# A change to a kernel

A Trainium2 kernel in raw Bass. Each change is traced through the code before it is run; then its result is given, and at the end why.

## The inputs

From the reference program:

~~~python
kernel_name = 'mk_prb_d4_jaxref_r8_529f4b'
~~~

The reference program's inputs, by name, type and shape:

~~~text
L0_attn_x: float32 [2, 1024, 128]
L0_attn_Wq: float32 [8, 128, 128]
L0_attn_bq: float32 [8, 128]
L0_attn_Wk: float32 [8, 128, 128]
L0_attn_bk: float32 [8, 128]
L0_attn_Wv: float32 [8, 128, 128]
L0_attn_bv: float32 [8, 128]
L0_attn_Wo: float32 [8, 128, 128]
L0_attn_bo: float32 [8, 128]
L0_attn_ln1_s: float32 [8, 128]
L0_attn_ln1_b: float32 [8, 128]
L0_attn_Wf1: float32 [8, 128, 512]
L0_attn_bf1: float32 [8, 512]
L0_attn_Wf2: float32 [8, 512, 128]
L0_attn_bf2: float32 [8, 128]
L0_attn_ln2_s: float32 [8, 128]
L0_attn_ln2_b: float32 [8, 128]
L0_ffn_in_proj_w: float32 [384, 128]
L0_ffn_in_proj_b: float32 [384]
L0_ffn_out_proj_w: float32 [128, 128]
L0_ffn_out_proj_b: float32 [128]
L0_ffn_ln1_g: float32 [128]
L0_ffn_ln1_b: float32 [128]
L0_ffn_ln2_g: float32 [128]
L0_ffn_ln2_b: float32 [128]
L0_ffn_w_group: float32 [128, 4]
L0_ffn_b_group: float32 [4]
L0_ffn_w_expert: float32 [4, 128, 2]
L0_ffn_b_expert: float32 [4, 2]
L0_ffn_w1: float32 [8, 128, 256]
L0_ffn_b1: float32 [8, 256]
L0_ffn_w2: float32 [8, 256, 128]
L0_ffn_b2: float32 [8, 128]
L1_attn_Wq: float32 [128, 128]
L1_attn_Wk: float32 [128, 128]
L1_attn_Wv: float32 [128, 128]
L1_attn_Wf: float32 [128, 256]
L1_attn_g_norm_w: float32 [32]
L1_attn_Wo: float32 [128, 128]
L1_ffn_gate_w: float32 [8, 128]
L1_ffn_W1: float32 [8, 128, 128]
L1_ffn_b1: float32 [8, 128]
L1_ffn_W2: float32 [8, 128, 128]
L1_ffn_b2: float32 [8, 128]
L2_attn_W_in: float32 [128, 512]
L2_attn_conv_w: float32 [256, 1, 4]
L2_attn_conv_b: float32 [256]
L2_attn_W_x: float32 [256, 33]
L2_attn_W_dt: float32 [1, 256]
L2_attn_b_dt: float32 [256]
L2_attn_A_log: float32 [256, 16]
L2_attn_D_param: float32 [256]
L2_attn_W_out: float32 [256, 128]
L2_ffn_gate_w: float32 [14, 128]
L2_ffn_w1: float32 [14, 128, 256]
L2_ffn_b1: float32 [14, 256]
L2_ffn_w2: float32 [14, 256, 128]
L2_ffn_b2: float32 [14, 128]
L3_attn_Wq: float32 [128, 128]
L3_attn_bq: float32 [128]
L3_attn_Wk: float32 [128, 128]
L3_attn_bk: float32 [128]
L3_attn_Wv: float32 [128, 128]
L3_attn_bv: float32 [128]
L3_attn_Wo: float32 [128, 128]
L3_attn_bo: float32 [128]
L3_ffn_w_gate: float32 [352, 128]
L3_ffn_w_up: float32 [352, 128]
L3_ffn_w_down: float32 [128, 352]
~~~

## The kernel

This version passes the check below. Parts that the changes do not touch are left out, as marked.

~~~python
from contextlib import ExitStack, contextmanager
import concourse.bass as bass
from concourse import mybir
F32 = mybir.dt.float32
BF16 = mybir.dt.bfloat16
ALU = mybir.AluOpType
ACT = mybir.ActivationFunctionType
AX = mybir.AxisListType
P = 128
D = 128
HALVES = 2
T = 1024
N = HALVES * T
BANK = 512
BOTH = range(HALVES)
# ... lines 16 to 23 left out
        first = self.base + len(self.lead)
# ... lines 25 to 32 left out
class Core:
    def __init__(self, nc, ctx):
        self.nc, self.ctx, self.taken = nc, ctx, []
# ... lines 36 to 39 left out
        self.at = [0, 0, 0, 0]
        self.quad = [ctx.enter_context(nc.psum_tensor(f"quad{h}", [P, 2 * T], F32)) for h in BOTH]
        self.slot = [[self.quad[h][:, k * T:(k + 1) * T] for k in range(2)] for h in BOTH]
# ... lines 43 to 47 left out
        self.ident = self.sb("ident", [P, P])
# ... lines 49 to 52 left out
    def sb(self, name, shape, dt=F32, ctx=None):
        return (ctx or self.ctx).enter_context(self.nc.sbuf_tensor(name, shape, dt))
    def sem(self, name):
        self.taken.append(self.nc.alloc_semaphore(name))
        return self.taken[-1]
# ... lines 58 to 66 left out
        self.at = [s.end for s in steps]
# ... lines 68 to 76 left out
def norms_pe(core, pe, items, S, ready=None):
    nc, (spe, sact, sdve, _) = core.nc, S
# ... lines 79 to 86 left out
    nc, (spe, sact, sdve, _) = core.nc, S
# ... lines 88 to 92 left out
        nc.scalar.activation(core.sq[h], core.slot[h][s[1]], ACT.Ln, bias=core.eps[eps][:, :]).then_inc(core.act_done[h], 1)
    for h, src, s, i, pre in items:
        act.wait_ge(core.act_done[h], sact.value(pre + "log", i))
        nc.scalar.activation(core.sq[h], core.sq[h], ACT.Exp, scale=-0.5).then_inc(core.act_done[h], 1)
def norm_pe(core, pe, streams, src, s, S, ready=None):
# ... lines 98 to 100 left out
def norm_dve(core, dve, h, out, s, S, i=0, pre=""):
    nc, (spe, sact, sdve, _) = core.nc, S
    dve.wait_ge(core.act_done[h], sact.value(pre + "rstd", i))
    nc.vector.tensor_tensor(out, core.slot[h][s[0]], core.sq[h], ALU.mult).then_inc(core.dve_done[h], 1)
def start(core, x_in):
    nc = core.nc
    S = spe, sact, sdve, spool = core.begin("centre var", "square log rstd", "scaled",
# ... lines 108 to 111 left out
        def _(sp):
            sp.dma_start(core.x[:, :], x_in).then_inc(x_landed, 16)
# ... lines 114 to 129 left out
        def _(pe):
            pe.wait_ge(x_landed, 16)
            pe.wait_ge(core.pool_done[1], spool.value("centre_w"))
            norm_pe(core, pe, BOTH, lambda h: half(core.x, h), (0, 1), S)
        @block.scalar
        def _(act):
            norm_act(core, act, BOTH, 1e-5, (0, 1), S)
        @block.vector
        def _(dve):
            for h in BOTH:
                norm_dve(core, dve, h, half(core.xn, h), (0, 1), S)
def residual_norm(core):
    nc = core.nc
    S = spe, sact, sdve, spool = core.begin("centre var", "square log rstd", "scaled", "")
    with nc.Block() as block:
        @block.tensor
        def _(pe):
            norm_pe(core, pe, BOTH, lambda h: half(core.x, h), (0, 1), S)
        @block.scalar
        def _(act):
            norm_act(core, act, BOTH, 1e-5, (0, 1), S)
        @block.vector
        def _(dve):
            for h in BOTH:
                norm_dve(core, dve, h, half(core.xn, h), (0, 1), S)
# ... lines 155 to 160 left out
        self.slot = [[core.slot[s // 2][s % 2][:, k * TS:(k + 1) * TS] for k in range(2)] for s in EVERY]
# ... lines 162 to 165 left out
def linear_blocks(core, w_att, w_f1, w_f2, cols):
# ... lines 167 to 174 left out
    S = spe, sact, sdve, spool = [Steps(0, text, B) for text in (
# ... lines 176 to 180 left out
        core.sem(n) for n in ("att_landed", "f1_landed", "f2_landed", "cols_landed", "cols_ready"))
    with ExitStack() as ctx:
        sb = lambda name, shape, dt=F32: core.sb(name, shape, dt, ctx)
# ... lines 184 to 192 left out
        sums = per_stream("sums", 2)
        totals = per_stream("totals", 2)
        def segments(engine, segment, enter=None, leave=None):
            fixed = lambda i: lambda c: col[:, i, c:c + 1]
            now, ahead = (lambda c: near[:, 0, c:c + 1]), (lambda c: near[:, 1, c:c + 1])
# ... lines 198 to 209 left out
        with nc.Block() as block:
# ... lines 211 to 282 left out
            def _(dve):
# ... lines 284 to 287 left out
                def segment(att, i, ca, net, j, cn):
# ... lines 289 to 295 left out
                    for s in att:
                        dve.wait_ge(done[s], sdve.value("Q", i))
                        dve.wait_ge(st.pe_done[s], spe.value("v", i))
                        nc.vector.scalar_tensor_tensor(out=mk[s][:, :], in0=st.slot[s][0], scalar=ca(BV), in1=k[s][:, :],
                                                       op0=ALU.add, op1=ALU.mult, accum_out=sums[s][:, 1:2]).then_inc(done[s], 1)
                    for s in att:
                        dve.wait_ge(done[s], sdve.value("kv", i))
                    for s in att:
                        nc.vector.tensor_tensor(totals[s][:, :], sums[att[0]][:, :], sums[att[1]][:, :], ALU.add).then_inc(done[s], 1)
                    for s in att:
# ... lines 306 to 308 left out
                        nc.vector.reciprocal(mk[s][:, :], mk[s][:, :]).then_inc(done[s], 1)
# ... lines 310 to 326 left out
                def enter(i):
                    nc.vector.tensor_copy(near[:, :, :], col[:, bass.ds(i, 2), :]).then_inc(cols_ready, 1)
# ... lines 329 to 336 left out
            def _(pool):
                done = st.pool_done
                for s in EVERY:
                    pool.wait_ge(st.dve_done[s], sdve.value("n2affine", B - 1))
                    x = core.x[:, s * TS:(s + 1) * TS]
                    nc.gpsimd.tensor_tensor(x, x, cur[s][:, :], ALU.add).then_inc(done[s], 1)
HEADS, HD = 16, 8
GROUPS, GH = 4, 4
KT = T // P
# ... lines 346 to 358 stand in the diff
        wv = sb("wv", [P, D])
        col = sb("colqk", [P, 2])
        vb = sb("vb", [P, D])
        full = [[sb(f"full{h}{i}", [P, T]) for i in range(2)] for h in BOTH]
# ... lines 363 to 374 stand in the diff
                sp.dma_start(col[:, :], cols).then_inc(att_w, 16)
                sp.dma_start(wv[:, :], w_v).then_inc(att_w, 16)
                sp.dma_start(vb[:, :], v_bias.partition_broadcast(P)).then_inc(att_w, 16)
                for h in BOTH:
                    for i, (dram, parts, n) in enumerate(((q_dram, Q_PARTS, "q"), (k_dram, K_PARTS, "k"))):
                        sp.wait_ge(core.dve_done[h], sdve.value(f"{n}2"))
                        rows = dram[h].rearrange("g j (t d) x -> t (g j) d x", d=HD)
                        for t, p in enumerate(parts):
                            sp.dma_start(rows[t], part[h][i][p][:, :]).then_inc(stacked, 16)
                    sp.wait_ge(core.dve_done[h], sdve.value("v"))
                    for g in range(GROUPS):
                        sp.dma_start(v_dram[h, g], v[h][:, :, g * GH * HD:(g + 1) * GH * HD]).then_inc(stacked, 16)
                sp.wait_ge(stacked, HALVES * (2 * TERMS + GROUPS) * 16)
            @block.tensor
            def _(pe):
                pe.wait_ge(att_w, 64)
# ... lines 391 to 394 left out
                for h in BOTH:
                    x = half(core.xn, h)
                    pe.wait_ge(core.act_done[h], sact.value("q"))
                    for t in range(KT):
# ... lines 399 to 402 left out
            def _(act):
                act.wait_ge(att_w, 64)
                for h in BOTH:
                    for i, n in enumerate("qk"):
                        act.wait_ge(core.pe_done[h], spe.value(n))
                        nc.scalar.activation(full[h][i][:, :], core.slot[h][i][:, :], ACT.Identity,
                                             bias=col[:, i:i + 1]).then_inc(core.act_done[h], 1)
            @block.vector
            def _(dve):
                dve.wait_ge(att_w, 64)
                for h in BOTH:
                    done = core.dve_done[h]
                    for i, n in enumerate("qk"):
# ... lines 416 to 420 left out
                            nc.vector.tensor_tensor(f[:, :], f[:, :], p[m][:, :], ALU.subtract).then_inc(done, 1)
                            dve.wait_ge(done, sdve.value(f"{n}r{m}"))
                            nc.vector.tensor_copy(p[m + 1][:, :], f[:, :]).then_inc(done, 1)
                    dve.wait_ge(core.pe_done[h], spe.value("v"))
# ... lines 425 to 623 stand in the diff
    out_w, cols_landed = core.sem("out_w"), core.sem("out_cols")
    with ExitStack() as ctx:
        sb = lambda name, shape, dt=F32: core.sb(name, shape, dt, ctx)
        w = sb("wout", [P, GROUPS, D])
        col = sb("colout", [P, 3])
        res = [sb(f"res{h}", [P, T]) for h in BOTH]
        with nc.Block() as block:
            @block.sync
            def _(sp):
                sp.dma_start(col[:, :], cols).then_inc(cols_landed, 16)
                sp.wait_ge(core.pool_done[1], spool.value("w_zero"))
                for j in range(GH):
                    sp.dma_start(w[32 * j:32 * j + HD, :, :], w_out[j]).then_inc(out_w, 16)
            @block.gpsimd
            def _(pool):
                for h in BOTH:
                    if h:
                        pool.wait_ge(core.pool_done[0], spool.value("w_zero"))
                    nc.gpsimd.memset(w[:, :, :], 0.0).then_inc(core.pool_done[h], 1)
            @block.tensor
            def _(pe):
                pe.wait_ge(out_w, GH * 16)
                for h in BOTH:
                    product(nc, core.slot[h][0], [(w[:, g, :], mixed[h][:, g, :]) for g in range(GROUPS)]).then_inc(core.pe_done[h], 1)
                norm_pe(core, pe, BOTH, lambda h: res[h][:, :], (0, 1), S,
                        ready=lambda h: pe.wait_ge(core.dve_done[h], sdve.value("res")))
            @block.scalar
            def _(act):
                norm_act(core, act, BOTH, 1e-5, (0, 1), S)
# ... lines 653 to 663 left out
TILES = N // P
def chained(eng, chained_steps, base=0):
    count = [base]
    def link(ins):
        count[0] += 1
        ins.then_inc(chained_steps, 1)
        eng.wait_ge(chained_steps, count[0])
# ... lines 671 to 684 left out
        self.load, self.store, self.gpsimd, self.logits, self.rest, self.scalar, self.vector, self.logits_copied = (
            programs[n] for n in ("load", "store", "gpsimd", "logits", "rest", "scalar", "vector", "logits_copied"))
def route(core, ctx, name, src, w_router, b_router, kind, E, comb_dram, cap=None):
    nc = core.nc
    EP = 8 if E <= 8 else 16
    R = w_router.shape[1]
    BLOCKS = TILES * EP // P
    w_landed, b_landed, set_up, logits_ready = (core.sem(f"{name}_{n}") for n in ("w_landed", "b_landed", "set_up", "logits_ready"))
    steps, shifted, exps_ready = (core.sem(f"{name}_{n}") for n in ("steps", "shifted", "exps_ready"))
    counted, counts_ready, comb_ready, turned, turned_copied, stored = (
        core.sem(f"{name}_{n}") for n in ("counted", "counts_ready", "comb_ready", "turned", "turned_copied", "stored"))
    sb = lambda n, shape, dt=F32: core.sb(f"{name}_{n}", shape, dt, ctx)
# ... lines 697 to 703 left out
    top, least, total, scale = (sb(n, [P, TILES]) for n in ("top", "least", "total", "scale"))
    pairs = [sb(f"pairs{i}", [P, TILES, 4]) for i in range(4)]
    load = sb("load", [P, EP])
# ... lines 707 to 712 left out
    def store(sp):
        sp.wait_ge(turned_copied, 1)
        rows = comb_dram.rearrange("e (b t p) -> b t e p", b=BLOCKS, p=P)
# ... lines 716 to 741 left out
    def vector(dve):
# ... lines 743 to 750 left out
        if kind == "groups":
            G = R - E
            group, expert = logits[:, :, 0:G], logits[:, :, G:R]
            first, second = (expert.rearrange("p t (g e) -> p t g e", e=2)[:, :, :, e] for e in range(2))
# ... lines 755 to 805 left out
    return Route(load=load_router, store=store, gpsimd=gpsimd, logits=find_logits, rest=rest, scalar=scalar, vector=vector,
                 logits_copied=steps)
def experts(core, name, src, w1, w2, b2, comb_dram, func, router):
# ... lines 809 to 813 left out
    hidden_ready, hidden_read, weighted, summed = (core.sem(f"{name}_{n}") for n in ("hidden_ready", "hidden_read", "weighted", "summed"))
    with ExitStack() as ctx:
        sb = lambda n, shape, dt=F32: core.sb(f"{name}_{n}", shape, dt, ctx)
# ... lines 817 to 822 left out
        ring = core.slot[0]
# ... lines 824 to 846 left out
            def _(pool):
                routing.gpsimd(pool)
# ... lines 849 to 914 left out
def layer_0_output(core, cols, x1):
    nc = core.nc
    S = spe, sact, sdve, spool = core.begin("centre var", "square log rstd", "res scaled affine join", "")
# ... lines 918 to 923 left out
            def _(sp):
                sp.dma_start(col[:, :], cols).then_inc(landed, 16)
            @block.tensor
            def _(pe):
                pe.wait_ge(core.dve_done[0], sdve.value("res"))
                pe.wait_ge(core.dve_done[1], sdve.value("res"))
                norm_pe(core, pe, BOTH, lambda h: res[h][:, :], (0, 1), S)
            @block.scalar
            def _(act):
                norm_act(core, act, BOTH, 1e-5, (0, 1), S)
# ... lines 934 to 946 left out
CHUNK = 64
CH = T // CHUNK
# ... lines 949 to 951 left out
    sb = lambda n, shape: core.sb(n, shape, F32, ctx)
# ... lines 953 to 955 left out
        "after": sb("m_after", [P, P]),
        "first": sb("m_first", [P, P]),
        "ends": sb("m_ends", [P, 2]),
        "heads": sb("m_heads", [P, P]),
# ... lines 960 to 963 left out
        def _(sp):
            for to, w in loads:
                sp.dma_start(to, w).then_inc(landed, 16)
            sp.wait_ge(landed, 16 * len(loads))
# ... lines 968 to 985 left out
def slot_attention_half(core, half_no, wt, wq, m, out):
    nc = core.nc
    GT = KT
    name = f"g{half_no}"
    sem = lambda n: core.sem(f"{name}_{n}")
    raw_ready, raw_copied = sem("raw_ready"), sem("raw_copied")
    with ExitStack() as ctx:
        sb = lambda n, shape, dt=F32: core.sb(f"{name}_{n}", shape, dt, ctx)
        raw = sb("raw", [P, GT, 512])
# ... lines 995 to 1000 left out
        qt = sb("qt", [P, T])
        kt = sb("kt", [P, GH4, T])
# ... lines 1003 to 1013 left out
            def _(pool):
                nc.gpsimd.memset(kt[:, :, :], 0.0).then_inc(cleared, 1)
                nc.gpsimd.memset(Skt[:, :, :], 0.0).then_inc(cleared, 1)
# ... lines 1017 to 1037 left out
                        last = nc.tensor.matmul(core.quad[i][:, t * 512 + HM:(t + 1) * 512], m["after"][:, :], f[:, tile, :],
                                                start=True, stop=True, skip_group_check=True)
# ... lines 1040 to 1276 left out
            def _(sp):
                sp.dma_start(wo[:, :], a["A1_wo"]).then_inc(landed, 16)
                for h in range(GH4):
                    sp.dma_start(gain[32 * h:32 * h + 32, :], a["A1_gain"]).then_inc(landed, 16)
            @block.tensor
            def _(pe):
                for h in BOTH:
                    pe.wait_ge(core.act_done[h], sact.value("square"))
                    product(nc, core.slot[h][0], [(m["heads"][:, :], core.sq[h])]).then_inc(core.pe_done[h], 1)
                pe.wait_ge(landed, 16 * (1 + GH4))
                for h in BOTH:
                    pe.wait_ge(core.dve_done[h], sdve.value("scaled"))
                    product(nc, core.slot[h][1], [(wo[:, :], core.cen[h])]).then_inc(core.pe_done[h], 1)
            @block.scalar
            def _(act):
                for h in BOTH:
                    nc.scalar.activation(core.sq[h], o[h][:, :], ACT.Square).then_inc(core.act_done[h], 1)
                for h in BOTH:
                    act.wait_ge(core.pe_done[h], spe.value("mean"))
                    nc.scalar.activation(core.sq[h], core.slot[h][0], ACT.Ln, bias=core.eps[1e-5][:, :]).then_inc(core.act_done[h], 1)
                    act.wait_ge(core.act_done[h], sact.value("log"))
                    nc.scalar.activation(core.sq[h], core.sq[h], ACT.Exp, scale=-0.5).then_inc(core.act_done[h], 1)
# ... lines 1299 to 1314 left out
    sem = lambda n: core.sem(f"ss_{n}")
    xd_dram = scratch("xd_dram", (HALVES, XR, T))
    with ExitStack() as ctx:
        sb = lambda n, shape, ctx=ctx: core.sb(f"ss_{n}", shape, F32, ctx)
        w_in, w_x, w_dt, w_out = sb("w_in", [P, 4 * P]), sb("w_x", [P, DD, XR]), sb("w_dt", [P, DD * P]), sb("w_out", [P, DD, D])
        cols = sb("cols", [P, DD, CONV + 3])
# ... lines 1321 to 1448 left out
        RING = 4
# ... lines 1450 to 1452 left out
        turns = [(h, s, d) for h in BOTH for s in range(NS) for d in range(DD)]
# ... lines 1454 to 1459 left out
                def _(sp):
                    for n in range(HALVES * NS):
                        h, s = n // NS, n % NS
                        if n >= 2:
                            sp.wait_ge(dbx_ready, DD * (n - 1))
                        sp.dma_start(bs[n % 2][:, :], xd_dram[h, NS + s].partition_broadcast(P)).then_inc(b_landed[n % 2], 16)
                @block.scalar
                def _(act):
                    for n, (h, s, d) in enumerate(turns):
                        if n >= RING:
                            act.wait_ge(scanned, n - RING + 1)
                        nc.scalar.activation(da[n % RING][:, :], dt[h][d][:, :], ACT.Exp, scale=neg_a[:, d, s:s + 1]).then_inc(da_ready, 1)
                @block.gpsimd
                def _(pool):
                    for n, (h, s, d) in enumerate(turns):
                        pool.wait_ge(b_landed[n // DD % 2], 16 * (n // DD // 2 + 1))
                        if n >= RING:
                            pool.wait_ge(summed, n - RING + 1)
                        nc.gpsimd.tensor_tensor(st[n % RING][:, :], u[h][d][:, :], bs[n // DD % 2][:, :], ALU.mult).then_inc(dbx_ready, 1)
# ... lines 1479 to 1535 left out
    scale = float(D) ** -0.5
    start = core.at[0]
    _, sact, sdve, _ = core.begin("", "q k v | exp turned mixed |", "| max neg recip norm | join", "", QT)
    spe = Steps(start, "q k v scores | next turned mixed | last_turned last_mixed out", QT - 1)
    core.at[0] = spe.end
# ... lines 1541 to 1545 left out
        sb = lambda n, shape: core.sb(f"ca_{n}", shape, F32, ctx)
        w, col = sb("w", [P, 4 * D]), sb("col", [P, 4])
        hide = sb("hide", [P, P])
        q, k, p, pt, mixed = ([sb(f"{n}{h}", [P, T]) for h in BOTH] for n in ("q", "k", "p", "pt", "mixed"))
# ... lines 1550 to 1554 left out
            def _(sp):
                sp.dma_start(w[:, :], w_qkvo).then_inc(landed, 16)
                sp.dma_start(col[:, :], cols).then_inc(landed, 16)
            @block.gpsimd
            def _(pool):
                link = chained(pool, built)
                link(nc.gpsimd.memset(hide[:, :], 0.0))
                link(nc.gpsimd.affine_select(out=hide[:, :], in_=hide[:, :], compare_op=ALU.is_ge, fill=-1e30,
                                             base=0, pattern=[[-1, P]], channel_multiplier=1))
# ... lines 1564 to 1659 left out
FCH = [(c, min(P, FI - c)) for c in range(0, FI, P)]
FP4_SCALE_STEPS = 4
def fp4_scales(core, link, jobs):
    nc = core.nc
    for v, r, sign, stat in jobs:
        scale, inv = stat[:, 0, :], stat[:, 1, :]
# ... lines 1666 to 1673 left out
def fp4_values(core, link, job, spare, signed=lambda: None):
# ... lines 1675 to 1678 left out
        link(core.nc.vector.scalar_tensor_tensor(out=u, in0=r, scalar=mid, in1=u, op0=ALU.is_gt, op1=ALU.add))
    link(core.nc.vector.tensor_scalar(w, r, 5.0, 2.0, ALU.is_gt, ALU.mult))
    for mid in (2.5, 3.5):
        link(core.nc.vector.scalar_tensor_tensor(out=w, in0=r, scalar=mid, in1=w, op0=ALU.is_gt, op1=ALU.add))
    link(core.nc.vector.scalar_tensor_tensor(out=u, in0=u, scalar=0.5, in1=w, op0=ALU.mult, op1=ALU.add))
# ... lines 1684 to 1689 left out
def fp4_net(core, w_gate, w_up, w_down, attention_beside):
    nc = core.nc
    name = "fp"
    sem = lambda n: core.sem(f"fp_{n}")
    WN = 2 * len(FCH) * P + FI
    HN = FT * FI // 2
    with ExitStack() as ctx:
        sb = lambda n, shape, ctx=ctx: core.sb(f"fp_{n}", shape, F32, ctx)
        IN = N + WN
# ... lines 1699 to 1707 left out
        landed, zeroed, turned, copied = sem("landed"), sem("zeroed"), sem("turned"), sem("copied")
        with ExitStack() as inner:
            raw = bufs[0][:, N:IN]
# ... lines 1711 to 1716 left out
            with nc.Block() as block:
                @block.gpsimd
                def _(pool):
                    for i in range(2):
                        at = (i * len(FCH) + 2) * P
# ... lines 1722 to 1728 left out
                def _(sp):
                    for i, w in enumerate((w_gate, w_up)):
                        for n, (c, size) in enumerate(FCH):
                            at = (i * len(FCH) + n) * P
                            sp.dma_start(raw[0:size, at:at + P], w[c:c + size, :]).then_inc(landed, 16)
                    sp.dma_start(raw[:, 2 * len(FCH) * P:], w_down).then_inc(landed, 16)
                    sp.wait_ge(landed, 16 * (2 * len(FCH) + 1))
                @block.tensor
                def _(pe):
                    for h in BOTH:
                        for t in range(FT):
                            last = nc.tensor.transpose(core.slot[h][0][:, t * P:(t + 1) * P], half(core.xn, h)[:, t * P:(t + 1) * P], core.ident[:, :])
                        last.then_inc(turned, 1)
# ... lines 1742 to 1755 left out
                def _(dve):
                    link = chained(dve, scaled)
                    for j, third in enumerate(thirds):
                        dve.wait_ge(abs_done, j + 1)
                        fp4_scales(core, link, [third])
# ... lines 1761 to 1775 left out
            with nc.Block() as block:
                @block.tensor
                def _(pe):
                    for i in range(2):
                        for n, (c, size) in enumerate(FCH):
                            at = (i * len(FCH) + n) * P
                            last = nc.tensor.transpose(core.slot[0][0][:, i * BANK + c:i * BANK + c + size], raw[0:size, at:at + P], core.ident[0:size, 0:size])
                    last.then_inc(w_turned, 1)
                    for n, (c, size) in enumerate(FCH):
                        at = 2 * len(FCH) * P + c
# ... lines 1786 to 1792 left out
                    for u in range(HALVES * FT // 2):
                        if u >= 2:
                            pe.wait_ge(h_done, u - 1)
                        for t in range(2):
                            at = (2 * u + t) * P
# ... lines 1798 to 1814 left out
                def _(act):
                    act.wait_ge(w_turned, 1)
                    for i in range(2):
                        nc.scalar.activation(gu_t[i][:, :], core.slot[0][0][:, i * BANK:i * BANK + FI], ACT.Identity).then_inc(w_copied, 1)
                    act.wait_ge(w_turned, 2)
                    for n, (c, size) in enumerate(FCH):
                        nc.scalar.activation(down_t[0:size, n, :], core.slot[0][1][0:size, n * P:(n + 1) * P], ACT.Identity).then_inc(w_copied, 1)
                    for h in BOTH:
                        act.wait_ge(w_turned, 3 + h)
                        nc.scalar.activation(half(xq, h), core.slot[1][h], ACT.Identity).then_inc(w_copied, 1)
                    for u in range(HALVES * FT // 2):
# ... lines 1826 to 1834 left out
                    for i, (h, n) in enumerate(units):
                        size = FCH[n][1]
                        act.wait_ge(h_turned, i + 1)
                        nc.scalar.activation(turned_h[h][0:size, n, :], core.slot[0][i % 2][0:size, :], ACT.Identity).then_inc(h_copied, 1)
                @block.gpsimd
                def _(pool):
                    for j, values in enumerate(hids):
                        pool.wait_ge(rounded, JOB_STEPS * j + 2)
                        pool.wait_ge(signs_done, j + 1)
                        fp4_signs(core, values).then_inc(signed, 1)
                @block.vector
                def _(dve):
                    link = chained(dve, rounded)
                    for u in range(HALVES * FT // 2):
                        h, t = divmod(2 * u, FT)
# ... lines 1850 to 1864 left out
def routed_branch_of_layer_0(core, a, scratch):
    q_dram = scratch("q_dram", (HALVES, GROUPS, GH, ROWS, T), BF16)
    k_dram = scratch("k_dram", (HALVES, GROUPS, GH, ROWS, T), BF16)
    v_dram = scratch("v_dram", (HALVES, GROUPS, P, KT, GH * HD))
# ... lines 1869 to 1878 stand in the diff
                (a["F0_router"], a["F0_router_b"], "groups", 8, comb))
        layer_0_output(core, a["F0_ln2"], x1)
def add_experts(core, name, clip=None):
    nc = core.nc
# ... lines 1883 to 1907 left out
        core = Core(nc, ctx)
# ... lines 1909 to 1928 left out
        def _(sp):
            sp.dma_start(out, core.x[:, :]).then_inc(stored, 16)
            sp.wait_ge(stored, 16)
# ... lines 1932 to 1935 left out
def kernel(**inputs):
# ... lines 1937 to 1989 left out
    scratch = lambda name, shape, dt=F32: nc.dram_tensor(name, shape, dt, kind="Internal").ap()
# ... lines 1991 to 1993 left out
~~~

## The check

Each version is built for the chip and then run in the instruction-level simulator with its race detector on. The run must end, and the outputs must be finite and agree with the reference within bounds. A version can fail by a data race, a semaphore race, a deadlock, NaN or inf, wrong values, a read of memory that it has not written, or a refusal by the build. The simulator fills memory that was never written with NaN and refuses most reads of bytes that still belong to an earlier tile.

## Change 1, to the kernel above

~~~diff
--- before.py
+++ after.py
@@ -346,13 +346,11 @@
 TERMS = 6
 Q_PARTS, K_PARTS = (0, 0, 1, 0, 2, 1), (0, 1, 0, 2, 0, 1)
 ROWS = TERMS * HD
-def attention_stacks(core, ctx):
-    return [[core.sb(f"{n}s{h}", [P, GH, T], BF16, ctx) for h in BOTH] for n in "qk"]
-def attention_inputs(core, w_qk, w_v, cols, v_bias, q_dram, k_dram, v_dram, stacks):
+def attention_inputs(core, w_qk, w_v, cols, v_bias, q_dram, k_dram, v_dram):
     nc = core.nc
     S = spe, sact, sdve, spool = core.begin(
         "q k v", "q k", "q0 qr0 q1 qr1 q2 k0 kr0 k1 kr1 k2 v", "")
-    att_w, stacked, rows_cleared = core.sem("att_w"), core.sem("stacked"), core.sem("rows_cleared")
+    att_w, stacked = core.sem("att_w"), core.sem("stacked")
     with ExitStack() as ctx:
         sb = lambda name, shape, dt=F32: core.sb(name, shape, dt, ctx)
         wqk = sb("wqk", [P, 2 * D])
@@ -363,12 +361,6 @@
         part = [[[sb(f"part{h}{i}{n}", [P, T], BF16) for n in range(3)] for i in range(2)] for h in BOTH]
         v = [sb(f"v{h}", [P, KT, D]) for h in BOTH]
         with nc.Block() as block:
-            @block.gpsimd
-            def _(pool):
-                for h in BOTH:
-                    for stack in stacks:
-                        nc.gpsimd.memset(stack[h][:, :, :], 0.0).then_inc(rows_cleared, 1)
-                pool.wait_ge(rows_cleared, 2 * HALVES)
             @block.sync
             def _(sp):
                 sp.dma_start(wqk[:, :], w_qk).then_inc(att_w, 16)
@@ -425,199 +417,220 @@
                     nc.vector.tensor_tensor(v[h][:, :, :], core.slot[h][0].rearrange("p (t d) -> p t d", d=D),
                                             vb[:, :].rearrange("p (a d) -> p a d", a=1).to_broadcast([P, KT, D]),
                                             ALU.add).then_inc(done, 1)
-def attention(core, q_dram, k_dram, v_dram, qs, ks, mixed):
+LN_EXP = "natural_log_exp_and_others"
+SETS = [(h, g) for h in BOTH for g in range(GROUPS)]
+CHUNKS = 2 * len(SETS)
+UNITS = 16
+PAIRS = UNITS // 2
+ALL = CHUNKS * UNITS
+def attention(core, q_dram, k_dram, v_dram, mixed):
     nc = core.nc
     scale = float(HD) ** -0.5
-    UNITS = GH * KT
-    SEARCHING = 6 * GH + 2
-    MAXES = 2 * UNITS
-    RING = MAXES + 4
+    LEAD = 26
+    BUFS = 3
+    TURN_AT, COPY_AT = UNITS + 2, UNITS + 3
+    OUT_AT, SUMS_AT, LOG_AT = UNITS + 3, UNITS + 5, UNITS + 6
     sem = core.sem
-    ones_set, ones_landed, stack_landed, v_landed = sem("ones_set"), sem("ones_landed"), [sem(f"stack_landed{h}") for h in BOTH], [sem(f"v_landed{h}") for h in BOTH]
-    scores_ready, weights_ready, weights_used = sem("scores_ready"), sem("weights_ready"), sem("weights_used")
-    bank_ready, bank_free, maxima_found, maxima_landed = sem("bank_ready"), sem("bank_free"), sem("maxima_found"), sem("maxima_landed")
-    sums_copied, sums_inverted, heads_done = sem("sums_copied"), sem("sums_inverted"), sem("heads_done")
-    READY, COPIED = 2, 1
+    vg_set, ones_set, ones_landed, sets_landed = sem("vg_set"), sem("ones_set"), sem("ones_landed"), sem("sets_landed")
+    searched, search_read, scored, weighed = sem("searched"), sem("search_read"), sem("scored"), sem("weighed")
+    negated, turned, turned_copied, maxima_landed = sem("negated"), sem("turned"), sem("turned_copied"), sem("maxima_landed")
+    weights_used, out_copied, sums_ready, logs_done, inv_done, heads_done = (
+        sem(n) for n in ("weights_used", "out_copied", "sums_ready", "logs_done", "inv_done", "heads_done"))
+    LOADS = 5
+    turns = []
+    for k in range(LEAD):
+        turns.append(("search", k))
+    for r in range(ALL):
+        turns.append(("weigh", r))
+        if r + LEAD < ALL:
+            turns.append(("search", r + LEAD))
+    place = {turn: u for u, turn in enumerate(turns)}
     with ExitStack() as ctx:
         sb = lambda name, shape, dt=F32: core.sb(name, shape, dt, ctx)
-        zeros = sb("zeros", [GH, T], BF16)
-        vg = [sb(f"vg{h}", [P, KT, GH, 32]) for h in BOTH]
-        ones = sb("ones", [GH, T], BF16)
+        qs = [sb(f"qs{i}", [P, 2, T], BF16) for i in range(BUFS)]
+        ks = [sb(f"ks{i}", [P, 2, T], BF16) for i in range(BUFS)]
+        vg = [sb(f"vg{i}", [P, KT, GH, 32]) for i in range(BUFS)]
+        ones = sb("ones", [2, T], BF16)
         spread = sb("spread", [P, P])
-        weights = sb("weights", [P, 2, GH, T])
+        weights = [sb(f"weights{i}", [P, 2, 2, BANK]) for i in range(BUFS)]
         best = sb("best", [P, UNITS, 2])
         neg = sb("neg", [P, UNITS])
-        negb = [sb(f"negb{i}", [UNITS // 2, P], BF16) for i in range(2)]
-        raw = sb("raw", [P, T])
-        inv = sb("inv", [P, T])
-        score = [core.quad[0][:, i * T:(i + 1) * T] for i in range(2)]
-        out = core.quad[1][:, 0:T]
-        bank = [core.quad[1][:, T + i * BANK:T + (i + 1) * BANK] for i in range(2)]
-        def use(n, k):
-            return k + 2 if isinstance(n, int) and n < 0 else n * RING + (RING + k)
+        negb = [sb(f"negb{i}", [UNITS, P], BF16) for i in range(2)]
+        raw = [sb(f"raw{i}", [P, BANK]) for i in range(2)]
+        inv = [sb(f"inv{i}", [P, BANK]) for i in range(2)]
+        ring = [core.quad[0][:, 0:T], core.quad[0][:, T:2 * T], core.quad[1][:, 0:T]]
+        out = [core.quad[1][:, T + i * BANK:T + (i + 1) * BANK] for i in range(2)]
+        pair_of = lambda turn: ring[place[turn] % BUFS]
+        def released(eng, turn):
+            before = place[turn] - BUFS
+            if before >= 0:
+                kind, i = turns[before]
+                eng.wait_ge(search_read if kind == "search" else weighed, i + 1)
         with nc.Block() as block:
             @block.sync
             def _(sp):
-                sp.wait_ge(ones_set, 7)
-                for h in BOTH:
-                    sp.dma_start(ks[h][ROWS:ROWS + 1, :, :], ones[:, :]).then_inc(ones_landed, 16)
-                def load(h, g):
-                    sp.dma_start(qs[h][ROWS:ROWS + 1, :, :], zeros[:, :]).then_inc(stack_landed[h], 16)
-                    sp.dma_start(qs[h][0:ROWS, :, :], q_dram[h, g].rearrange("j r t -> r j t")).then_inc(stack_landed[h], 16)
-                    sp.dma_start(ks[h][0:ROWS, :, :], k_dram[h, g].rearrange("j r t -> r j t")).then_inc(stack_landed[h], 16)
-                    sp.dma_start(vg[h][:, :, :, 0:HD].rearrange("p t j d -> p (t j) d"),
-                                 v_dram[h, g].rearrange("p t (j d) -> p (t j) d", d=HD)).then_inc(v_landed[h], 16)
-                def maxima_rows(n, h):
-                    for i in range(2):
-                        sp.wait_ge(bank_free, use(n - 1, MAXES + i + 1))
-                        for j in range(2):
-                            sp.dma_start(qs[h][ROWS:ROWS + 1, 2 * i + j, :], negb[i][j * KT:(j + 1) * KT, :]).then_inc(maxima_landed, 16)
-                load(0, 0)
-                load(1, 0)
-                maxima_rows(0, 0)
-                def turn(n, h, g, more):
-                    if h == 0 or more:
-                        maxima_rows(n + 1, 1 - h)
-                    if more:
-                        sp.wait_ge(weights_used, n * KT + KT)
-                        load(h, g + 1)
-                with sp.Fori(0, GROUPS - 1) as g:
-                    for h in BOTH:
-                        turn(g * 2 + h, h, g, True)
-                for h in BOTH:
-                    turn(2 * GROUPS - 2 + h, h, GROUPS - 1, False)
+                def load(n):
+                    h, g = SETS[n]
+                    if n >= BUFS:
+                        sp.wait_ge(weights_used, 2 * PAIRS * (n - BUFS + 1))
+                    for stack, dram in ((qs, q_dram), (ks, k_dram)):
+                        for par in range(2):
+                            sp.dma_start(stack[n % BUFS][64 * par:64 * par + ROWS, :, :],
+                                         dram[h, g, 2 * par:2 * par + 2].rearrange("j r t -> r j t")).then_inc(sets_landed, 16)
+                    sp.dma_start(vg[n % BUFS][:, :, :, 0:HD].rearrange("p t j d -> p (t j) d"),
+                                 v_dram[h, g].rearrange("p t (j d) -> p (t j) d", d=HD)).then_inc(sets_landed, 16)
+                def maxima_rows(m):
+                    n, c = m // 2, m % 2
+                    sp.wait_ge(turned_copied, m + 1)
+                    for j in range(GH):
+                        row = 64 * (j // 2) + ROWS
+                        sp.dma_start(qs[n % BUFS][row:row + 1, j % 2, c * BANK:(c + 1) * BANK],
+                                     negb[m % 2][4 * j:4 * j + 4, :]).then_inc(maxima_landed, 16)
+                sp.wait_ge(vg_set, BUFS)
+                load(0)
+                sp.wait_ge(ones_set, 1)
+                for i in range(BUFS):
+                    for par in range(2):
+                        row = 64 * par + ROWS
+                        sp.dma_start(ks[i][row:row + 1, :, :], ones[:, :]).then_inc(ones_landed, 16)
+                load(1)
+                load(2)
+                for m in range(CHUNKS):
+                    if m % 2 == 1 and m // 2 + 2 < len(SETS) and m // 2 + 2 >= BUFS:
+                        load(m // 2 + 2)
+                    maxima_rows(m)
             @block.gpsimd
             def _(pool):
+                for i in range(BUFS):
+                    nc.gpsimd.memset(vg[i][:, :, :, :], 0.0).then_inc(vg_set, 1)
                 nc.gpsimd.memset(ones[:, :], 1.0).then_inc(ones_set, 1)
-                nc.gpsimd.memset(zeros[:, :], 0.0).then_inc(ones_set, 1)
                 nc.gpsimd.memset(spread[:, :], 0.0).then_inc(ones_set, 1)
-                for h in BOTH:
-                    nc.gpsimd.memset(vg[h][:, :, :, HD:32], 0.0).then_inc(ones_set, 1)
-                pool.wait_ge(ones_set, 5)
-                for h in BOTH:
-                    nc.gpsimd.memset(vg[h][:, :, :, HD:HD + 1], 1.0).then_inc(ones_set, 1)
+                pool.wait_ge(vg_set, BUFS)
+                for i in range(BUFS):
+                    nc.gpsimd.memset(vg[i][:, :, :, HD:HD + 1], 1.0).then_inc(ones_set, 1)
+                pool.wait_ge(ones_set, 2 + BUFS)
                 nc.gpsimd.affine_select(out=spread[:, :].rearrange("p (j c) -> p j c", c=32),
                                         in_=spread[:, :].rearrange("p (j c) -> p j c", c=32),
                                         compare_op=ALU.not_equal, fill=1.0, base=-HD,
                                         pattern=[[-32, GH], [0, 32]], channel_multiplier=1).then_inc(ones_set, 1)
+                for m in range(CHUNKS):
+                    (h, g), c = SETS[m // 2], m % 2
+                    pool.wait_ge(inv_done, m + 1)
+                    nc.gpsimd.tensor_tensor(mixed[h][:, g, c * BANK:(c + 1) * BANK], raw[m % 2][:, :], inv[m % 2][:, :],
+                                            ALU.mult).then_inc(heads_done, 1)
             @block.tensor
             def _(pe):
-                pe.wait_ge(ones_set, 8)
-                pe.wait_ge(ones_landed, 32)
-                pe.sem_inc(bank_ready, 2)
-                def maxima(n, h, g, lo, hi):
-                    for k in range(lo, hi):
-                        j, qt, c = k // (2 * KT), k // 2 % KT, k % 2
-                        if k == 0:
-                            pe.wait_ge(stack_landed[h], g * 48 + 48)
-                        pe.wait_ge(bank_free, use(n - 1, k - 1))
-                        nc.tensor.matmul(bank[k % 2], qs[h][:, j, qt * P:(qt + 1) * P], ks[h][:, j, c * BANK:(c + 1) * BANK],
-                                         start=True, stop=True).then_inc(bank_ready, 1)
-                def turned(n):
-                    for i in range(2):
-                        pe.wait_ge(bank_free, use(n - 1, MAXES + i - 1))
-                        pe.wait_ge(maxima_found, n + 1)
-                        nc.tensor.transpose(bank[i][0:UNITS // 2, 0:P], neg[:, i * UNITS // 2:(i + 1) * UNITS // 2],
-                                            core.ident[:, :]).then_inc(bank_ready, 1)
-                def scores(n, h, kt, j):
-                    if kt == 0 and j == 0:
-                        pe.wait_ge(maxima_landed, n * 64 + 64)
-                    pe.wait_ge(weights_ready, n * UNITS + (kt * GH + j - 2 + 1 + READY))
-                    for c in range(2):
-                        last = nc.tensor.matmul(score[j % 2][:, c * BANK:(c + 1) * BANK], ks[h][:, j, kt * P:(kt + 1) * P],
-                                                qs[h][:, j, c * BANK:(c + 1) * BANK], start=True, stop=True)
-                    last.then_inc(scores_ready, 1)
-                def weighted(n, h, g, kt, c):
-                    if kt == 0 and c == 0:
-                        pe.wait_ge(v_landed[h], g * 16 + 16)
-                        pe.wait_ge(sums_copied, n + COPIED)
-                    if c == 0:
-                        pe.wait_ge(weights_ready, n * UNITS + (kt * GH + GH + READY))
+                def search(k):
+                    m, i = divmod(k, UNITS)
+                    n, qt, slot, c = m // 2, 4 * (m % 2) + i // 4, i // 2 % 2, i % 2
+                    if i == 0 and m % 2 == 0:
+                        pe.wait_ge(sets_landed, 16 * LOADS * (n + 1))
+                    released(pe, ("search", k))
+                    to = pair_of(("search", k))
+                    for par in range(2):
+                        rows = slice(64 * par, 64 * par + ROWS)
+                        last = nc.tensor.matmul(to[:, par * BANK:(par + 1) * BANK], qs[n % BUFS][rows, slot, qt * P:(qt + 1) * P],
+                                                ks[n % BUFS][rows, slot, c * BANK:(c + 1) * BANK], start=True, stop=True)
+                    last.then_inc(searched, 1)
+                    if k >= TURN_AT and (k - TURN_AT) % UNITS == 0:
+                        turn_maxima((k - TURN_AT) // UNITS)
+                def turn_maxima(m):
+                    pe.wait_ge(negated, m + 1)
+                    if m >= 2:
+                        pe.wait_ge(logs_done, m - 1)
+                    nc.tensor.transpose(out[m % 2][0:UNITS, 0:P], neg[:, :], core.ident[:, :]).then_inc(turned, 1)
+                def weigh(r):
+                    m, i = divmod(r, UNITS)
+                    n, c, kt, slot = m // 2, m % 2, i // 2, i % 2
+                    if i == 0:
+                        pe.wait_ge(maxima_landed, 16 * GH * (m + 1))
+                    released(pe, ("weigh", r))
+                    to = pair_of(("weigh", r))
+                    for par in range(2):
+                        rows = slice(64 * par, 64 * par + ROWS + 1)
+                        last = nc.tensor.matmul(to[:, par * BANK:(par + 1) * BANK], ks[n % BUFS][rows, slot, kt * P:(kt + 1) * P],
+                                                qs[n % BUFS][rows, slot, c * BANK:(c + 1) * BANK], start=True, stop=True)
+                    last.then_inc(scored, 1)
+                def use(p):
+                    m, kt = divmod(p, PAIRS)
+                    n = m // 2
+                    pe.wait_ge(weighed, 2 * p + 2)
+                    if kt == 0:
+                        pe.wait_ge(turned_copied, m + 1)
+                        if m >= 2:
+                            pe.wait_ge(logs_done, m - 1)
                     for j in range(GH):
-                        last = nc.tensor.matmul(out[32 * j:32 * j + 32, c * BANK:(c + 1) * BANK], vg[h][:, kt, j, :],
-                                                weights[:, kt % 2, j, c * BANK:(c + 1) * BANK], start=(kt == 0), stop=(kt == KT - 1))
-                    if c == 1:
-                        last.then_inc(weights_used, 1)
-                def sums(n, first):
-                    pe.wait_ge(sums_copied, n + 1 + COPIED)
-                    for c in range(2):
-                        pe.wait_ge(bank_free, use(n, first + c - 1))
-                        nc.tensor.matmul(bank[c], spread[:, :], raw[:, c * BANK:(c + 1) * BANK], start=True, stop=True).then_inc(bank_ready, 1)
-                def turn(n, h, g, more):
-                    ahead = h == 0 or more
-                    g2 = g if h == 0 else g + 1
-                    searched = 0
-                    for kt in range(KT):
-                        for j in range(GH):
-                            scores(n, h, kt, j)
-                            if kt and j % 2:
-                                weighted(n, h, g, kt - 1, j // 2)
-                            if ahead and kt:
-                                upto = min(((kt - 1) * GH + j + 1) * MAXES // SEARCHING, MAXES)
-                                maxima(n + 1, 1 - h, g2, searched, upto)
-                                searched = upto
-                                if kt == KT - 1 and j == 2:
-                                    turned(n + 1)
-                    for c in range(2):
-                        weighted(n, h, g, KT - 1, c)
-                    sums(n, MAXES + 2 if ahead else 0)
-                maxima(0, 0, 0, 0, MAXES)
-                turned(0)
-                with pe.Fori(0, GROUPS - 1) as g:
-                    for h in BOTH:
-                        turn(g * 2 + h, h, g, True)
-                for h in BOTH:
-                    turn(2 * GROUPS - 2 + h, h, GROUPS - 1, False)
+                        last = nc.tensor.matmul(out[m % 2][32 * j:32 * j + 32, :], vg[n % BUFS][:, kt, j, :],
+                                                weights[p % BUFS][:, j % 2, j // 2, :], start=(kt == 0), stop=(kt == KT - 1))
+                    last.then_inc(weights_used, 1)
+                def sums(m):
+                    pe.wait_ge(out_copied, m + 1)
+                    nc.tensor.matmul(out[m % 2], spread[:, :], raw[m % 2][:, :], start=True, stop=True).then_inc(sums_ready, 1)
+                pe.wait_ge(ones_set, 3 + BUFS)
+                pe.wait_ge(ones_landed, 32 * BUFS)
+                for kind, i in turns:
+                    if kind == "search":
+                        search(i)
+                        if i == ALL - 1:
+                            turn_maxima(CHUNKS - 1)
+                        continue
+                    weigh(i)
+                    if i % 2 and i > 1:
+                        use(i // 2 - 1)
+                    if i >= SUMS_AT and (i - SUMS_AT) % UNITS == 0:
+                        sums((i - SUMS_AT) // UNITS)
+                use(ALL // 2 - 1)
+                sums(CHUNKS - 1)
             @block.scalar
             def _(act):
-                act.sem_inc(weights_ready, READY)
-                def turn(n):
-                    for kt in range(KT):
-                        act.wait_ge(weights_used, n * KT + kt - 1) if not isinstance(n, int) or n * KT + kt - 1 > 0 else None
-                        for j in range(GH):
-                            act.wait_ge(scores_ready, n * UNITS + (kt * GH + j + 1))
-                            nc.scalar.activation(weights[:, kt % 2, j, :], score[j % 2], ACT.Exp, scale=scale).then_inc(weights_ready, 1)
-                turn(0)
-                with act.Fori(1, 2 * GROUPS) as n:
-                    turn(n)
+                nc.scalar.preload_act_table_set(LN_EXP)
+                def copy_out(m):
+                    act.wait_ge(weights_used, PAIRS * (m + 1))
+                    if m >= 2:
+                        act.wait_ge(heads_done, m - 1)
+                    nc.scalar.activation(raw[m % 2][:, :], out[m % 2], ACT.Identity).then_inc(out_copied, 1)
+                def invert(m):
+                    act.wait_ge(sums_ready, m + 1)
+                    nc.scalar.activation(inv[m % 2][:, :], out[m % 2], ACT.Ln).then_inc(logs_done, 1)
+                    act.wait_ge(logs_done, m + 1)
+                    nc.scalar.activation(inv[m % 2][:, :], inv[m % 2][:, :], ACT.Exp, scale=-1.0).then_inc(inv_done, 1)
+                for r in range(ALL):
+                    p, slot = r // 2, r % 2
+                    if slot == 0 and p >= BUFS:
+                        act.wait_ge(weights_used, p - BUFS + 1)
+                    act.wait_ge(scored, r + 1)
+                    nc.scalar.activation(weights[p % BUFS][:, slot, :, :].rearrange("p a t -> p (a t)"), pair_of(("weigh", r)),
+                                         ACT.Exp, scale=scale).then_inc(weighed, 1)
+                    if r >= OUT_AT and (r - OUT_AT) % UNITS == 0:
+                        copy_out((r - OUT_AT) // UNITS)
+                    if r >= LOG_AT and (r - LOG_AT) % UNITS == 0:
+                        invert((r - LOG_AT) // UNITS)
+                copy_out(CHUNKS - 1)
+                invert(CHUNKS - 1)
             @block.vector
             def _(dve):
-                dve.sem_inc(bank_free, 2)
-                dve.sem_inc(sums_copied, COPIED)
-                def maxima(n, h):
-                    dve.wait_ge(maxima_found, n) if not isinstance(n, int) or n else None
-                    for k in range(MAXES):
-                        dve.wait_ge(bank_ready, use(n - 1, k + 1))
-                        nc.vector.tensor_reduce(best[:, k // 2, k % 2:k % 2 + 1], bank[k % 2], AX.X, ALU.max).then_inc(bank_free, 1)
-                    dve.wait_ge(bank_free, use(n - 1, MAXES))
-                    nc.vector.tensor_reduce(neg[:, :], best[:, :, :], AX.X, ALU.max, negate=True).then_inc(maxima_found, 1)
-                    if not isinstance(n, int) or n:
-                        dve.wait_ge(maxima_landed, n * 64)
-                    for i in range(2):
-                        dve.wait_ge(bank_ready, use(n - 1, MAXES + i + 1))
-                        nc.vector.tensor_copy(negb[i][:, :], bank[i][0:UNITS // 2, 0:P]).then_inc(bank_free, 1)
-                def turn(n, h, g, more):
-                    ahead = h == 0 or more
-                    if ahead:
-                        maxima(n + 1, 1 - h)
-                    first = MAXES + 2 if ahead else 0
-                    dve.wait_ge(weights_used, n * KT + KT)
-                    if not isinstance(n, int) or n:
-                        dve.wait_ge(heads_done, n)
-                    nc.vector.tensor_copy(raw[:, :], out).then_inc(sums_copied, 1)
-                    for c in range(2):
-                        dve.wait_ge(bank_ready, use(n, first + c + 1))
-                        nc.vector.reciprocal(inv[:, c * BANK:(c + 1) * BANK], bank[c]).then_inc(bank_free, 1)
-                    dve.wait_ge(bank_free, use(n, first + 2))
-                    dve.wait_ge(sums_copied, n + 1 + COPIED)
-                    at = mixed[h][:, g, :] if isinstance(g, int) else mixed[h][:, bass.ds(g, 1), :].rearrange("p a t -> p (a t)")
-                    nc.vector.tensor_tensor(at, raw[:, :], inv[:, :], ALU.mult).then_inc(heads_done, 1)
-                maxima(0, 0)
-                with dve.Fori(0, GROUPS - 1) as g:
-                    for h in BOTH:
-                        turn(g * 2 + h, h, g, True)
-                for h in BOTH:
-                    turn(2 * GROUPS - 2 + h, h, GROUPS - 1, False)
+                def copy_turned(m):
+                    dve.wait_ge(turned, m + 1)
+                    if m >= 2:
+                        dve.wait_ge(maxima_landed, 16 * GH * (m - 1))
+                    nc.vector.tensor_copy(negb[m % 2][:, :], out[m % 2][0:UNITS, 0:P]).then_inc(turned_copied, 1)
+                heads = best[:, :, :].rearrange("p (a s q) c -> p a s q c", a=2, s=2)
+                for k in range(ALL):
+                    m, i = divmod(k, UNITS)
+                    qt, slot, c = i // 4, i // 2 % 2, i % 2
+                    if i == 0 and m:
+                        dve.wait_ge(negated, m)
+                    dve.wait_ge(searched, k + 1)
+                    nc.vector.tensor_reduce(heads[:, :, slot, qt, c], pair_of(("search", k)).rearrange("p (a t) -> p a t", a=2),
+                                            AX.X, ALU.max).then_inc(search_read, 1)
+                    if k >= COPY_AT and (k - COPY_AT) % UNITS == 0:
+                        copy_turned((k - COPY_AT) // UNITS)
+                    if i == UNITS - 1:
+                        dve.wait_ge(search_read, k + 1)
+                        if m:
+                            dve.wait_ge(turned, m)
+                        nc.vector.tensor_reduce(neg[:, :], best[:, :, :], AX.X, ALU.max, negate=True).then_inc(negated, 1)
+                copy_turned(CHUNKS - 1)
 def attention_output(core, w_out, cols, mixed, x1):
     nc = core.nc
     S = spe, sact, sdve, spool = core.begin("o centre var", "square log rstd", "res scaled affine", "w_zero")
@@ -1869,10 +1882,9 @@
     with ExitStack() as ctx:
         x1 = core.sb("x1", [P, N], ctx=ctx)
         with ExitStack() as inner:
-            stacks = attention_stacks(core, inner)
-            attention_inputs(core, a["F0_qk"], a["F0_v"], a["F0_qk_cols"], a["F0_v_bias"], q_dram, k_dram, v_dram, stacks)
+            attention_inputs(core, a["F0_qk"], a["F0_v"], a["F0_qk_cols"], a["F0_v_bias"], q_dram, k_dram, v_dram)
             mixed = [core.sb(f"mixed{h}", [P, GROUPS, T], ctx=inner) for h in BOTH]
-            attention(core, q_dram, k_dram, v_dram, *stacks, mixed)
+            attention(core, q_dram, k_dram, v_dram, mixed)
             attention_output(core, a["F0_out"], a["F0_out_cols"], mixed, x1)
         comb = scratch("comb0", (8, N))
         experts(core, "e0", x1, a["F0_w1"], a["F0_w2"], a["F0_b2"], comb, ACT.Relu,
~~~

### Trace

1. Hunks in order.
 - `attention_stacks` goes, with the `stacks` argument, `rows_cleared` and the Pool memsets with their wait.
 - `attention` is rewritten as unrolled turns. It uses `qs`/`ks`/`vg`/`weights` in 3 buffers and three 2-bank pairs in `ring` (quad0 whole, quad1 first half). Two banks `out` lie in quad1's second half. `negb`, `raw` and `inv` are double.
 - New semaphores: `vg_set`, `sets_landed`, `searched`, `search_read`, `scored`, `weighed`, `negated`, `turned`, `turned_copied`, `out_copied`, `sums_ready`, `logs_done`, `inv_done`.
 - The caller drops `stacks`.

2. Constants. `SETS` has 8 entries, CHUNKS=16, UNITS=16, PAIRS=8, ALL=256, LEAD=26. TURN_AT=18, COPY_AT=19, OUT_AT=19, SUMS_AT=21, LOG_AT=22. `turns` holds searches 0..25, then weigh 0, search 26, ..., weigh 229, search 255, then weigh 230..255 alone.

3. Space. Removed per partition: 32 KiB of stacks, and 32 KiB of old `weights`. Added: `qs` 12, `ks` 12, `vg` 12, `weights` 24, `raw` and `inv` 8. The total shrinks, so no sum is needed.

4. Set-up counts. Does PE's `pe.wait_ge(ones_set, 3 + BUFS)` = 6 add up? The `ones` and `spread` memsets give 2, three column memsets 5, `affine_select` 6. `vg_set` reaches 3 before `load(0)` writes columns 0:8, and Pool then writes only 8:9, so these are disjoint. `ones_landed` is waited at its full 96. The removed block had only its own wait on `rows_cleared`. Closed.

5. Were all operand bytes written? Search reads rows 0:48 and 64:112, which are loaded. Weigh reads 49 rows from each base. Row 48/112 of `ks` comes from `ones`, and that of `qs` comes from `maxima_rows` for exactly columns `c * BANK:(c + 1) * BANK`. Rows 49..63 are never read. The two row tiles write different banks (`par * BANK`), which the Trainium skill's PSUM page requires.

6. Indices. Head j = 2·par+slot. `best` unit is a·8+s·4+q = 4j+q, and `maxima_rows` takes `negb` rows 4j..4j+3. Weights are stored [slot, par] and read as `[:, j % 2, j // 2, :]`. They agree.

7. Ring reuse. `released` waits on the reader of the turn three earlier, by `search_read` or `weighed` at i+1. Turn 0..2 skip it. `weights[p % 3]` waits `weights_used` p-2, which is use(p-3) complete. Closed.

8. `sets_landed`. `load(0)`, `load(1)` and `load(2)` are issued with no wait on the earlier landings, 5 DMAs of 16 each. PE's first wait is `16 * LOADS * (n + 1)` = 80, while 240 can arrive. Can load 1 or 2 fill that count? The Trainium skill's DMA page says completion is not FIFO per issuing engine, and that two DMAs sharing a semaphore can let a wait pass early. Nothing printed closes this: a mixed 80 is possible. The same holds for 160. It is a possible semaphore race, dependent on completion order.

9. `maxima_landed`: PE waits 64(m+1) at weigh 16m. `maxima_rows(m+1)` needs `turned_copied` m+2, hence `turn_maxima(m+1)` at search 16m+34, which follows weigh 16m+8 on PE. So the next four DMAs start only after that wait passed. Closed by PE's order.

10. `out` bank sharing, middle trip m=5, bank 1. `turn_maxima(5)` comes at search 98, right after weigh 72. It waits `negated` 6 and `logs_done` 4, that is chunk 3's log. On ACT `invert(3)` runs at r = 22+48 = 70 and needs `scored` 71, from weigh 70, already issued. `sums(3)` stands at weigh 69, and `copy_out(3)` at r=67 needs `weights_used` 32, from use(31) issued at weigh 65. So it goes through, with two weighs of slack. `use(40)` at kt==0 then waits `turned_copied` 6 and `logs_done` 4, so the transpose is copied before `out[1]` is rewritten.

11. `raw`/`inv`: `copy_out(m)` waits `heads_done` m-1, which follows `inv_done`, `logs_done` and `sums_ready` of m-2. All earlier readers are finished. Closed.

12. First trip of the turn: `turn_maxima(0)` at search 18 needs `negated` 1, given after DVE's search 15. `copy_turned(0)` follows at k=19, then `maxima_rows(0)`, and weigh 0 waits 64. At that point PE has issued searches 0..25, so DVE reaches k=19. No cycle.

13. SP order: `load(3)` at m=3 waits `weights_used` 16, from use(15) at weigh 33. `maxima_rows(3)` behind it is needed at weigh 48. Search of set 3 begins at k=96, after weigh 69. No cycle.

14. Last trip. `turn_maxima(15)` would fall at search 18+240 = 258, which does not exist. So the line `if i == ALL - 1: turn_maxima(CHUNKS - 1)` issues it right after search 255, directly after weigh 229 rather than 232. Does its wait still get met? With m=15 it executes `pe.wait_ge(logs_done, m - 1)` = 14, so `invert(13)` must have run its Ln. `invert(13)` is reached when `(r - LOG_AT) % UNITS == 0`, r = 22+208 = 230. Before it the ACT loop at r=230 has `act.wait_ge(scored, r + 1)` = 231. The 231st `scored` is from weigh 230.

15. Where is weigh 230 on PE? In `turns` it stands after search 255, so after `turn_maxima(15)`. PE is halted on `logs_done` 14, with `scored` at 230. ACT did exp 229, then sits at `scored` 231, with `logs_done` 13 from `invert(12)` at r=214. Could another line raise `logs_done`? Only `invert` increments it, and the trailing `invert(CHUNKS - 1)` comes after the loop. `sums(13)` at weigh 229 was issued, but its reader is behind the blocked wait. Each waits on the other on every schedule.

16. Earlier turns do not share this: m=14 is at search 242, after weigh 216, needing `invert(12)` at r=214. Only the last chunk is short, by one weigh.

17. Weighing. Step 15 is a certain cycle between the Tensor and Scalar queues near the end of the attention block, independent of timing. Step 8 is a possible semaphore race met earlier in time, if the detector counts unordered DMA completions on one queue. The certain fault ranks first. The forecast is a hang, with the shared `sets_landed` count as the second candidate.

Verdict before the run: it deadlocks (chance of passing: 3 in 100).

### Result

The version failed with a semaphore race.

~~~text
SemaphoreRace: PE (I-1458) waits for semaphore $114 sets_landed >= 80, which can be met by SP (I-1274) (incremented it to 16), SP (I-1275) (incremented it to 32), SP (I-1276) (incremented it to 48), SP (I-1277) (incremented it to 64), SP (I-1278) (incremented it to 80) and also by SP (I-1286) (incremented it to 96), SP (I-1287) (incremented it to 112), SP (I-1288) (incremented it to 128), SP (I-1289) (incremented it to 144), SP (I-1290) (incremented it to 160): on hardware the wait may pass after either.
~~~

## Trying a fix

Step 8 found the reported race: PE waits `sets_landed` >= 80 for SP's I-1274 to I-1278, `load(0)`, while I-1286 to I-1290, `load(1)`, are unordered with them and can fill the count. Step 15 found the cycle at `turn_maxima(15)`. The patch orders loads and moves that call.

~~~diff
--- before.py
+++ after.py
@@ -474,4 +474,6 @@
                     if n >= BUFS:
                         sp.wait_ge(weights_used, 2 * PAIRS * (n - BUFS + 1))
+                    if n:
+                        sp.wait_ge(sets_landed, 16 * LOADS * n)
                     for stack, dram in ((qs, q_dram), (ks, k_dram)):
                         for par in range(2):
@@ -572,8 +574,8 @@
                     if kind == "search":
                         search(i)
-                        if i == ALL - 1:
-                            turn_maxima(CHUNKS - 1)
                         continue
                     weigh(i)
+                    if i == ALL - UNITS + TURN_AT - LEAD:
+                        turn_maxima(CHUNKS - 1)
                     if i % 2 and i > 1:
                         use(i // 2 - 1)
~~~

Every load after the first now starts behind the full count of the earlier loads, so no later increment can fill PE's wait. `turn_maxima(15)` now follows weigh 232, so ACT can pass `scored` 231 and give `logs_done` 14; its rows are needed only at weigh 240. No semaphore or space is added. The remaining risk is a further fault that the early race hid, perhaps in the `vg` columns or in other shared counts; a pass is likelier. Chance of passing: 77 in 100.

The patched version passed the check.

The pass confirms the added `sets_landed` wait and the moved `turn_maxima(15)` together, and neither hunk was tested alone; the patched version was not run on a chip. The race is cured with more order than needed: `load(1)` and `load(2)` no longer overlap the load before them, and `maxima_rows(0)`, which follows `load(2)` in SP's order, is now issued only after `load(0)` and `load(1)` have landed. One semaphore per buffer would keep that overlap at the cost of two more semaphores.

## Why change 1 failed

A wait that different unordered increments can meet is refused. By the Trainium skill's DMA page, completion is not FIFO per issuing engine, and DMAs sharing a semaphore can let a wait pass early. On a chip, PE could search over `qs` or `ks` rows that have not arrived, so a chip would be harmed too (not run). Before the change, `stack_landed[h]` served one half, whose next load waited for `weights_used`.

The trace in hindsight. Step 8 reached the cause, with the right lines and the right rule. The fault lies in step 17, which ranked it second as "a possible semaphore race" and left open whether the detector counts unordered DMA completions on one queue; it does. PE's wait stands before search 0, while the suspected cycle comes after weigh 229.

The cycle of steps 14 and 15 recounts correctly: `turn_maxima(15)` needs `logs_done` 14, while ACT needs `scored` 231. No run shows it, since the first run ended at the race. The patched version does not have it, because `if i == ALL - UNITS + TURN_AT - LEAD:` places the call after weigh 232.

Step 3's own list does not show that the total shrinks: it removes 64 KiB and adds 68. The conclusion holds once the old `vg` (8 KiB) and the old `raw` and `inv` (8 KiB) are also taken off.

Step 13 is loose by one: search 96 comes directly after weigh 70. Step 9 holds for PE's `maxima_landed` wait, but never visited the DVE wait in `copy_turned`. The same order closes that one: rows m - 1 are issued only after PE has passed 64(m - 1).

To carry over. When a change prefetches several DMA loads on one counting semaphore, check whether a later load can be issued before the wait for an earlier one has passed. If it can, and nothing else orders it behind the earlier load's landing, the checker reports the semaphore race, and it does so before a deadlock that can be reached only after that wait.
